# A change to a kernel

A Trainium2 kernel in Tile for eight cores. Each change is traced through the code before it is run; then its result is given, and at the end why.

## The inputs

From the reference program:

~~~python
kernel_name = 'mk_macaron_d1_jaxref_r8_64c3c9'
_drawn_inputs = setup_float32
def setup_float32(seed: int=0):
    np.random.seed(seed)
    _w = jnp.asarray
    def _L0_attn_setup():
        import jax, jax.numpy as jnp
        import numpy as np
        import math
        DIM = 128
        HEADS = 16
        DIM_K = DIM // HEADS
        SEQ = 256
        def _rope_tables(seq_len, dim):
            pos = jnp.arange(seq_len, dtype=jnp.float32)[:, None]
            freqs = jnp.exp(jnp.arange(0, dim, 2, dtype=jnp.float32) * (-math.log(10000.0) / dim))
            ang = pos * freqs
            return (jnp.cos(ang), jnp.sin(ang))
        def _apply_rope(x, cos, sin):
            even = x[..., ::2]
            odd = x[..., 1::2]
            return jnp.concatenate([even * cos - odd * sin, even * sin + odd * cos], axis=-1)
        key = jax.random.key(0)
        ks = jax.random.split(key, 6)
        B, S, D = (2, SEQ, DIM)
        scale = 1.0 / math.sqrt(D)
        return {'x': jax.random.normal(ks[0], (B, S, D), dtype=jnp.float32), 'wq': jax.random.normal(ks[1], (D, D), dtype=jnp.float32) * scale, 'wk': jax.random.normal(ks[2], (D, D), dtype=jnp.float32) * scale, 'wv': jax.random.normal(ks[3], (D, D), dtype=jnp.float32) * scale, 'wo_w': jax.random.normal(ks[4], (D, D), dtype=jnp.float32) * scale, 'wo_b': jax.random.normal(ks[5], (D,), dtype=jnp.float32) * 0.01}
    _L0_attn_in = _L0_attn_setup()
    def _L0_ffn_setup():
        import jax, jax.numpy as jnp
        import numpy as np
        E = 16
        K = 4
        B, S, H, I = (4, 128, 128, 256)
        key = jax.random.key(0)
        k0, k1, k2, k3 = jax.random.split(key, 4)
        scale = 0.02
        return {'hidden_states': jax.random.normal(k0, (B, S, H), jnp.float32), 'router_w': jax.random.normal(k1, (H, E), jnp.float32) * scale, 'router_b': jnp.zeros((E,), jnp.float32), 'w1': jax.random.normal(k2, (E, H, I), jnp.float32) * scale, 'b1': jnp.zeros((E, I), jnp.float32), 'w2': jax.random.normal(k3, (E, I, H), jnp.float32) * scale, 'b2': jnp.zeros((E, H), jnp.float32)}
    _L0_ffn_in = _L0_ffn_setup()
    _d = {'L0_attn_x': _L0_attn_in['x'], 'L0_attn_wq': _L0_attn_in['wq'], 'L0_attn_wk': _L0_attn_in['wk'], 'L0_attn_wv': _L0_attn_in['wv'], 'L0_attn_wo_w': _L0_attn_in['wo_w'], 'L0_attn_wo_b': _L0_attn_in['wo_b'], 'L0_ffn_router_w': _L0_ffn_in['router_w'], 'L0_ffn_router_b': _L0_ffn_in['router_b'], 'L0_ffn_w1': _L0_ffn_in['w1'], 'L0_ffn_b1': _L0_ffn_in['b1'], 'L0_ffn_w2': _L0_ffn_in['w2'], 'L0_ffn_b2': _L0_ffn_in['b2']}
    _x0 = _d['L0_attn_x']
    _d['L0_attn_x'] = jax.random.normal(jax.random.fold_in(jax.random.key(0), 1), (1, 2048, 128), dtype=_x0.dtype)
    del _x0
    return _d
def setup_float32(seed=0):
    import zlib
    import numpy as np
    out = dict(_drawn_inputs(seed))
    spreads = {'L0_ffn_router_b': (0.0, 0.1), 'L0_ffn_b1': (0.0, 0.8), 'L0_ffn_b2': (0.0, 0.1)}
    factors = {'L0_attn_wo_b': 4.698, 'L0_ffn_w1': 2.998, 'L0_ffn_w2': 2.694}
    for name, (base, spread) in spreads.items():
        noise = np.random.default_rng([zlib.crc32(name.encode()), seed]).standard_normal(out[name].shape)
        drawn = base * np.exp(spread * noise) if base else spread * noise
        out[name] = jnp.asarray(drawn.astype(out[name].dtype))
    for name, factor in factors.items():
        out[name] = (out[name] * factor).astype(out[name].dtype)
    return out
def setup_inputs():
    return {k: jnp.asarray(v).astype(jnp.bfloat16) for k, v in setup_float32(0).items()}
~~~

## The kernel

This version passes the check below.

~~~python
import math
import numpy as np
import concourse.bass as bass
from concourse import mybir
BF = mybir.dt.bfloat16
F32 = mybir.dt.float32
U32 = mybir.dt.uint32
ALU = mybir.AluOpType
ACTF = mybir.ActivationFunctionType
AX = mybir.AxisListType
E, I, H = 16, 256, 128
NH, DK = 16, 8
KC = 128 + NH * 9
GROUPS = [list(range(8))]
def input_shard_spec():
    return {"L0_attn_x": (None, ("core_a", "core_b", "hbm"), None)}
def _rope_table():
    pos = np.arange(2048, dtype=np.float32)[:, None]
    freqs = np.exp(np.arange(0, 128, 2, dtype=np.float32) * (-math.log(10000.0) / 128)).astype(np.float32)
    ang = (pos * freqs).astype(np.float32)
    cos, sin = np.cos(ang), np.sin(ang)
    out = np.zeros((8, 128, 2, 256), np.float32)
    for r in range(8):
        for t in range(2):
            rows = r * 256 + 2 * np.arange(128) + t
            for half in range(2):
                out[r, half * 64:(half + 1) * 64, 0, t * 128:(t + 1) * 128] = cos[rows].T
                out[r, half * 64:(half + 1) * 64, 1, t * 128:(t + 1) * 128] = sin[rows].T
    return out.reshape(8, 128, 512)
def _consts():
    ident = np.eye(128, dtype=np.float32)
    mask = np.zeros((128, 4), np.float32)
    mask[np.arange(128), (np.arange(128) // 8) % 4] = 1.0
    iota = np.tile(np.arange(16, dtype=np.uint32), (128, 4)).view(np.float32)
    return np.concatenate([ident, mask, iota], axis=1)
def kernel(tc, ins, outs):
    nc = tc.nc
    x_in = ins["L0_attn_x"]
    rope_dram = nc.inline_tensor(_rope_table(), name="rope_tab")
    const_dram = nc.inline_tensor(_consts(), name="const_tab")
    from contextlib import ExitStack
    with ExitStack() as ctx:
        P = ctx.enter_context(tc.sbuf_pool(name="persist", bufs=1))
        W = ctx.enter_context(tc.sbuf_pool(name="work", bufs=2))
        HB = ctx.enter_context(tc.sbuf_pool(name="hid", bufs=6))
        SM = ctx.enter_context(tc.sbuf_pool(name="small", bufs=4))
        PB = ctx.enter_context(tc.sbuf_pool(name="probs", bufs=4))
        PSP = ctx.enter_context(tc.psum_pool(name="ps", bufs=1))
        count = [0]
        def bank(b, shape, nm, dt=F32):
            count[0] += 1
            return PSP.tile(shape, dt, name=f"{nm}_{count[0]}", offset=2048 * b)
        x_bf = P.tile([128, 2, H], BF, name="x_bf")
        cst = P.tile([128, 196], F32, name="cst")
        ident = cst[:, 0:128]
        maskj = cst[:, 128:132]
        iota4 = cst[:, 132:196].bitcast(U32).rearrange("p (j e) -> p j e", j=4)
        b1p = P.tile([128, I], BF, name="b1p")
        ind = [P.tile([128, 4, 128], BF, name=f"ind{u}") for u in range(4)]
        warm = P.tile([128, 512], BF, name="warm")
        econ = P.tile([128, 3], F32, name="econ")
        nhalf = P.tile([128, 1], F32, name="nhalf")
        w1 = [P.tile([128, 4, I], BF, name=f"w1_{j}") for j in range(4)]
        w2 = [P.tile([128, 4, I], BF, name=f"w2_{j}") for j in range(4)]
        rw = P.tile([128, E], BF, name="rw")
        rwf = P.tile([128, E], F32, name="rwf")
        identb = P.tile([128, 128], BF, name="identb")
        maskT = P.tile([128, 4, 128], BF, name="maskT")
        rb = P.tile([128, E], BF, name="rb")
        b2r = P.tile([16, H], BF, name="b2r")
        wraw = P.tile([128, 4, 128], BF, name="wraw")
        wob = P.tile([128, H], BF, name="wob")
        rope = P.tile([128, 2, 256], F32, name="rope")
        nc.vector.memset(warm[:], 0.0)
        nc.vector.memset(b1p[:], 0.0)
        nc.gpsimd.memset(nhalf[:], -0.5)
        nc.gpsimd.memset(econ[:], math.e)
        def load_w1(j, eng):
            eng.dma_start(out=w1[j][:], in_=ins["L0_ffn_w1"][4 * j:4 * j + 4, :, :].rearrange("e h i -> h e i"))
        def load_w2(j, eng):
            eng.dma_start(out=w2[j][:], in_=ins["L0_ffn_w2"][4 * j:4 * j + 4, :, :].rearrange("e (p c) h -> p e (c h)", c=2))
        def row(ap, n):
            return ap.rearrange("(o e) -> o e", o=1).broadcast_to([128, n])
        pid = nc.partition_id()
        nc.sync.dma_start(out=x_bf[:], in_=x_in[0, :, :].rearrange("(p t) h -> p t h", t=2))
        nc.scalar.dma_start(out=cst[:], in_=const_dram[:, :])
        load_w1(0, nc.sync)
        nc.scalar.dma_start(out=b1p[0:16, :], in_=ins["L0_ffn_b1"][:, :])
        nc.sync.dma_start(out=rw[:], in_=ins["L0_ffn_router_w"][:, :])
        nc.sync.dma_start(out=rb[:], in_=row(ins["L0_ffn_router_b"][:], E))
        nc.scalar.preload_act_table(ACTF.Gelu)
        load_w1(1, nc.sync)
        load_w2(0, nc.sync)
        nc.sync.dma_start(out=b2r[:], in_=ins["L0_ffn_b2"][:, :])
        load_w1(2, nc.sync)
        load_w2(1, nc.sync)
        load_w1(3, nc.sync)
        load_w2(2, nc.sync)
        load_w2(3, nc.sync)
        for u in range(4):
            nc.scalar.copy(out=ind[u][:], in_=ident[:, 4 * u:4 * u + 4].unsqueeze(2).broadcast_to([128, 4, 128]))
            if u == 1:
                nc.scalar.copy(out=rwf[:], in_=rw[:])
        nc.scalar.copy(out=identb[:], in_=ident)
        nc.scalar.copy(out=maskT[:], in_=maskj.unsqueeze(2).broadcast_to([128, 4, 128]))
        nc.sync.dma_start(out=wraw[:, 0, :], in_=ins["L0_attn_wq"][:, :])
        nc.sync.dma_start(out=wraw[:, 1, :], in_=ins["L0_attn_wk"][:, :])
        nc.sync.dma_start(out=wraw[:, 2, :], in_=ins["L0_attn_wv"][:, :])
        nc.sync.dma_start(out=wraw[:, 3, :], in_=ins["L0_attn_wo_w"][:, :])
        nc.sync.dma_start(out=rope[:].rearrange("p a b -> p (a b)"), in_=rope_dram[bass.ds(pid, 1), :, :].rearrange("o p f -> (o p) f"))
        nc.sync.dma_start(out=wob[:], in_=row(ins["L0_attn_wo_b"][:], H))
        pool_pid = nc.gpsimd.partition_id()
        pool_slot = [(pool_pid + (i + 1)) % 8 for i in range(7)]
        def warm_up(n, b):
            wps = bank(b, [128, 512], "wps")
            for _ in range(n):
                nc.tensor.matmul(wps[:], lhsT=warm[:, 0:128], rhs=warm[:], start=True, stop=True)
        warm_up(7, 7)
        def ln_stats(src):
            st = SM.tile([128, 6], F32, tag="st", name="st")
            nc.vector.bn_stats(out=st[:], in_=src)
            mv = SM.tile([128, 2], F32, tag="mv", name="mv")
            nc.vector.bn_aggr(out=mv[:], in_=st[:])
            rs = SM.tile([128, 1], F32, tag="rs", name="rs")
            ve = SM.tile([128, 1], F32, tag="ve", name="ve")
            nc.vector.tensor_scalar_add(ve[:], mv[:, 1:2], 1e-5)
            nc.gpsimd.tensor_tensor(out=rs[:], in0=ve[:], in1=nhalf[:], op=ALU.pow)
            return mv, rs
        def ln_apply(src, dst, mv, rs):
            nc.vector.tensor_scalar(out=dst, in0=src, scalar1=mv[:, 0:1], scalar2=rs[:], op0=ALU.subtract, op1=ALU.mult)
        class Moe:
            def __init__(self, t, xs, nm, ps, hps, pos, engs):
                self.t, self.xs, self.nm = t, xs, f"{nm}{t}"
                self.ps, self.hps, self.pos = ps, hps, pos
                self.xTf_copy, self.c_copy = engs
                self.hT, self.hp, self.po = {}, {}, {}
                self.xT = P.tile([128, H], BF, name=f"xT{self.nm}")
                self.acc = [P.tile([128, H], F32, name=f"acc{self.nm}_{k}") for k in range(3)]
            def pre(self):
                mv, rs = ln_stats(self.xs)
                yield
                xn = W.tile([128, H], F32, tag="xn", name="xn")
                ln_apply(self.xs, xn[:], mv, rs)
                ch = bank(self.ps, [128, 512], "ch")
                pt, pl, pc, pb = ch[:, 0:128], ch[:, 128:144], ch[0:16, 144:272], ch[:, 272:400]
                nc.tensor.transpose(out=pt, in_=xn[:], identity=ident)
                nc.vector.tensor_copy(out=self.xT[:], in_=pt)
                xTf = W.tile([128, H], F32, tag="xTf", name="xTf")
                self.xTf_copy(out=xTf[:], in_=pt)
                yield
                nc.tensor.matmul(pl, lhsT=xTf[:], rhs=rwf[:], start=True, stop=True)
                lg = SM.tile([128, E], F32, tag="lg", name="lg")
                nc.vector.tensor_tensor(out=lg[:], in0=pl, in1=rb[:], op=ALU.add)
                v8 = SM.tile([128, 8], F32, tag="v8", name="v8")
                nc.vector.max(out=v8[:], in_=lg[:])
                z = SM.tile([128, 3], F32, tag="z", name="z")
                nc.vector.tensor_tensor(out=z[:], in0=v8[:, 1:4], in1=v8[:, 0:1].broadcast_to([128, 3]), op=ALU.subtract)
                ez = P.tile([128, 4], F32, name=f"ez{self.nm}")
                nc.gpsimd.memset(ez[:, 0:1], 1.0)
                nc.gpsimd.tensor_tensor(out=ez[:, 1:4], in0=econ[:], in1=z[:], op=ALU.pow)
                i8 = SM.tile([128, 8], U32, tag="i8", name="i8")
                nc.vector.max_index(out=i8[:], in_max=v8[:], in_values=lg[:])
                eq = SM.tile([128, 4, E], F32, tag="eq", name="eq")
                nc.vector.tensor_tensor(out=eq[:], in0=iota4, in1=i8[:, 0:4].unsqueeze(2).broadcast_to([128, 4, E]), op=ALU.is_equal)
                ssum = SM.tile([128, 1], F32, tag="ssum", name="ssum")
                nc.vector.tensor_reduce(out=ssum[:], in_=ez[:], axis=AX.X, op=ALU.add)
                eqw = SM.tile([128, 4, E], F32, tag="eqw", name="eqw")
                nc.vector.tensor_tensor(out=eqw[:], in0=eq[:], in1=ez[:].unsqueeze(2).broadcast_to([128, 4, E]), op=ALU.mult)
                ri = SM.tile([128, 1], F32, tag="ri", name="ri")
                nc.vector.reciprocal(out=ri[:], in_=ssum[:])
                em = SM.tile([128, E], F32, tag="em", name="em")
                nc.vector.tensor_reduce(out=em[:], in_=eqw[:].rearrange("p j e -> p e j"), axis=AX.X, op=ALU.add)
                self.cw = P.tile([128, E], F32, name=f"cw{self.nm}")
                nc.vector.tensor_scalar(out=self.cw[:], in0=em[:], scalar1=ri[:], scalar2=0.5, op0=ALU.mult, op1=ALU.mult)
                yield
                nc.tensor.transpose(out=pc, in_=self.cw[:], identity=ident)
                cT = SM.tile([16, 128], BF, tag="cT", name="cT")
                self.c_copy(out=cT[:], in_=pc)
                yield
                nc.tensor.matmul(pb, lhsT=cT[:], rhs=b2r[:], start=True, stop=True)
                pbS = W.tile([128, H], F32, tag="pbS", name="pbS")
                self.c_copy(out=pbS[:], in_=pb)
                nc.gpsimd.tensor_tensor(out=self.acc[2][:], in0=pbS[:], in1=self.xs, op=ALU.add)
                yield
            def bias(self, u):
                hp = bank(self.hps[u], [128, 2, 4, 128], "hp")
                for c in range(2):
                    nc.tensor.matmul(hp[:, c, :, :], lhsT=b1p[:].rearrange("e (p c) -> e c p", c=2)[:, c, :],
                                     rhs=ind[u][:], start=True, stop=True, skip_group_check=True)
                self.hp[u] = hp
            def l1(self, u):
                if u not in self.hp:
                    self.bias(u)
                hp = self.hp.pop(u)
                for c in range(2):
                    for ee in range(4):
                        wt = w1[u][:, ee, :].rearrange("h (p c) -> h c p", c=2)
                        nc.tensor.matmul(hp[:, c, ee, :], lhsT=wt[:, c, :], rhs=self.xT[:], start=False, stop=True,
                                         skip_group_check=True)
                hT = HB.tile([128, 2, 4, 128], BF, tag="hT", name="hT")
                nc.scalar.activation(out=hT[:].rearrange("p c e n -> p (c e n)"), in_=hp[:].rearrange("p c e n -> p (c e n)"), func=ACTF.Gelu)
                self.hT[u] = hT
            def l2(self, u):
                hT = self.hT.pop(u)
                po = self.po[u] = bank(self.pos[u], [128, 4, H], "po")
                for ee in range(4):
                    for c in range(2):
                        nc.tensor.matmul(po[:, ee, :], lhsT=hT[:, c, ee, :], rhs=w2[u][:, ee, c * 128:(c + 1) * 128],
                                         start=(c == 0), stop=(c == 1))
            def add(self, u):
                po = self.po.pop(u)
                for ee in range(4):
                    e = 4 * u + ee
                    cw = self.cw[:, e:e + 1]
                    if ee == 3 and u < 3:
                        tmp = W.tile([128, H], F32, tag="tmp", name="tmp")
                        nc.scalar.activation(out=tmp[:], in_=po[:, ee, :], func=ACTF.Copy, scale=cw)
                        nc.gpsimd.tensor_tensor(out=self.acc[2][:], in0=self.acc[2][:], in1=tmp[:], op=ALU.add)
                        continue
                    acc = self.acc[ee % 2]
                    if u == 0 and ee < 2:
                        nc.vector.tensor_scalar(out=acc[:], in0=po[:, ee, :], scalar1=cw, scalar2=None, op0=ALU.mult)
                    else:
                        nc.vector.scalar_tensor_tensor(out=acc[:], in0=po[:, ee, :], scalar=cw, in1=acc[:],
                                                       op0=ALU.mult, op1=ALU.add)
                    if ee == 1 and u == 3:
                        nc.vector.tensor_tensor(out=acc[:], in0=acc[:], in1=self.acc[2][:], op=ALU.add)
            def final(self, dst):
                nc.vector.tensor_tensor(out=dst, in0=self.acc[0][:], in1=self.acc[1][:], op=ALU.add)
        def step(g, n=1):
            for _ in range(n):
                next(g, None)
        wT = P.tile([128, 6, 128], BF, name="wT")
        def prep_weights():
            pw = bank(7, [128, 4, 128], "pw", BF)
            for i in range(4):
                nc.tensor.transpose(out=pw[:, i, :], in_=wraw[:, i, :], identity=identb[:])
            yield
            for i in range(2):
                pt = pw[:, i, :].rearrange("p (e two) -> p two e", two=2)
                for half in range(2):
                    nc.scalar.copy(out=wT[:, 2 * i, 64 * half:64 * half + 64], in_=pt[:, half, :])
                nc.scalar.mul(wT[:, 2 * i + 1, 0:64], pt[:, 1, :], -1.0)
                nc.scalar.copy(out=wT[:, 2 * i + 1, 64:128], in_=pt[:, 0, :])
            nc.scalar.copy(out=wT[:, 4:6, :], in_=pw[:, 2:4, :])
        x1 = [P.tile([128, H], F32, name=f"x1_{t}") for t in range(2)]
        kv_own = [P.tile([128, KC], BF, name=f"kv_own{t}") for t in range(2)]
        kv_rem = [P.tile([128, 8, KC], BF, name=f"kv_rem{t}") for t in range(2)]
        kv_ord = [[P.tile([128, KC], BF, name=f"kv_ord{t}_{i}") for i in range(7)] for t in range(2)]
        qm = [P.tile([128, 4, 128], BF, name=f"qm{t}") for t in range(2)]
        for t in range(2):
            nc.gpsimd.memset(kv_own[t][:, 128:KC], 1.0)
        def heads(ap, d):
            return ap.rearrange("p (h d) -> p h d", h=NH)
        def qkv(t, cc):
            mv, rs = ln_stats(x1[t][:])
            xn = W.tile([128, H], BF, tag="xnb", name="xnb")
            ln_apply(x1[t][:], xn[:], mv, rs)
            ps = bank(6, [128, 2, 512], "qkvps")
            pt = ps[:, 0, 0:64].bitcast(BF)
            pk = ps[:, 0, 128:384].rearrange("p (a n) -> p a n", a=2)
            pv_ = ps[:, 0, 384:512]
            pq = ps[:, 1, 0:256].rearrange("p (a n) -> p a n", a=2)
            nc.tensor.transpose(out=pt, in_=xn[:], identity=identb[:])
            xT2 = W.tile([128, H], BF, tag="xT2", name="xT2")
            nc.vector.tensor_copy(out=xT2[:], in_=pt)
            yield
            for ab in range(2):
                nc.tensor.matmul(pk[:, ab, :], lhsT=wT[:, 2 + ab, :], rhs=xT2[:], start=True, stop=True)
            nc.tensor.matmul(pv_, lhsT=xT2[:], rhs=wT[:, 4, :], start=True, stop=True)
            for ab in range(2):
                nc.tensor.matmul(pq[:, ab, :], lhsT=wT[:, ab, :], rhs=xT2[:], start=True, stop=True)
            nc.scalar.copy(out=heads(kv_own[t][:, 128:KC], 9)[:, :, 0:8], in_=heads(pv_, 8))
            t1 = W.tile([128, 2, 128], F32, tag="t1", name="t1")
            nc.vector.tensor_tensor(out=t1[:], in0=pk, in1=rope[:, :, t * 128:(t + 1) * 128], op=ALU.mult)
            nc.vector.tensor_tensor(out=kv_own[t][:, 0:128], in0=t1[:, 0, :], in1=t1[:, 1, :], op=ALU.add)
            recv = cc.sems[t]
            inc = cc.remote_dma_broadcast_einops(kv_rem[t][:], kv_own[t][:], remote_sem=recv, repeat="R p f -> S p R f")
            cc.wait_inc(recv, inc, acquire=[kv_rem[t][:]])
            t2 = W.tile([128, 2, 128], F32, tag="t2", name="t2")
            nc.vector.tensor_tensor(out=t2[:], in0=pq, in1=rope[:, :, t * 128:(t + 1) * 128], op=ALU.mult)
            qT = W.tile([128, 128], BF, tag="qT", name="qT")
            nc.vector.tensor_tensor(out=qT[:], in0=t2[:, 0, :], in1=t2[:, 1, :], op=ALU.add)
            nc.vector.tensor_tensor(out=qm[t][:], in0=qT[:].unsqueeze(1).broadcast_to([128, 4, 128]), in1=maskT[:], op=ALU.mult)
            yield
        def reorder(t):
            for i in range(7):
                nc.gpsimd.tensor_copy(out=kv_ord[t][i][:], in_=kv_rem[t][:, bass.ds(pool_slot[i], 1), :].rearrange("p o f -> p (o f)"))
        scale = 1.0 / math.sqrt(DK)
        att = [P.tile([128, H], BF, name=f"att{t}") for t in range(2)]
        x2 = [P.tile([128, H], F32, name=f"x2_{t}") for t in range(2)]
        xw = [P.tile([128, H], F32, name=f"xw_{t}") for t in range(2)]
        class Attn:
            lag = []
            turn = 0
            def __init__(self, qt):
                self.qt = qt
                self.pv = bank(4 + qt, [128, NH, 9], "pv")
                self.n = 0
            def half(self, src):
                half, kT, vv = self.n % 2, src[:, 0:128], heads(src[:, 128:KC], 9)
                first, last = self.n == 0, self.n == 31
                self.n += 1
                sc = bank((0, 2, 6)[Attn.turn % 3], [128, 2, 4, 128], "sc")
                Attn.turn += 1
                for gg in range(2):
                    g = 2 * half + gg
                    nc.tensor.matmul(sc[:, gg, :, :], lhsT=kT[32 * g:32 * g + 32, :], rhs=qm[self.qt][32 * g:32 * g + 32, :, :], start=True, stop=True)
                pr = PB.tile([128, 8, 128], BF, tag="pr", name="pr")
                nc.scalar.activation(out=pr[:], in_=sc[:].rearrange("p a b c -> p (a b) c"), func=ACTF.Exp, scale=scale)
                def pv():
                    for hh in range(8):
                        h = 8 * half + hh
                        nc.tensor.matmul(self.pv[:, h, :], lhsT=pr[:, hh, :], rhs=vv[:, h, :], start=(first and hh == 0), stop=(last and hh == 7), skip_group_check=True)
                Attn.lag.append(pv)
                while len(Attn.lag) > 2:
                    Attn.lag.pop(0)()
            @staticmethod
            def drain():
                while Attn.lag:
                    Attn.lag.pop(0)()
        def post(qt, at):
            pv = at.pv
            rc = SM.tile([128, NH], F32, tag="rc", name="rc")
            nc.vector.reciprocal(out=rc[:], in_=pv[:, :, 8])
            nc.vector.tensor_tensor(out=heads(att[qt][:], 8), in0=pv[:, :, 0:8], in1=rc[:].unsqueeze(2).broadcast_to([128, NH, DK]), op=ALU.mult)
            yield
            ps = bank(4 + qt, [128, 512], "wops")
            pt, po = ps[:, 0:64].bitcast(BF), ps[:, 64:192]
            nc.tensor.transpose(out=pt, in_=att[qt][:], identity=identb[:])
            aT = W.tile([128, H], BF, tag="aT", name="aT")
            nc.vector.tensor_copy(out=aT[:], in_=pt)
            yield
            nc.tensor.matmul(po, lhsT=aT[:], rhs=wT[:, 5, :], start=True, stop=True)
            nc.vector.tensor_tensor(out=x2[qt][:], in0=po, in1=xw[qt][:], op=ALU.add)
            yield
        ET = mybir.EngineType
        ctx.enter_context(tc.manual_schedule(engines={ET.PE, ET.Activation, ET.Pool, ET.SP}))
        act, dve = nc.scalar.copy, nc.vector.tensor_copy
        mA = Moe(0, x_bf[:, 0, :], "a", 6, (0, 2, 4, 0), (4, 5, 4, 5), (act, act))
        mB = Moe(1, x_bf[:, 1, :], "a", 7, (2, 0, 2, 0), (4, 5, 4, 5), (act, act))
        gA, gB = mA.pre(), mB.pre()
        step(gA)
        step(gB)
        mA.bias(0)
        step(gA)
        step(gB)
        mA.bias(1)
        mA.l1(0)
        step(gA)
        mA.l1(1)
        step(gB)
        mA.l1(2)
        mA.l1(3)
        mB.l1(0)
        step(gA)
        mA.l2(0)
        step(gA)
        mA.add(0)
        mB.l1(1)
        step(gB)
        mA.l2(1)
        mA.add(1)
        step(gB)
        mB.l1(2)
        mA.l2(2)
        mA.add(2)
        pw = prep_weights()
        step(pw)
        mA.l2(3)
        mA.add(3)
        mA.final(x1[0][:])
        mB.l1(3)
        step(pw)
        with tc.collective(replica_groups=GROUPS, shared_outs=[kv_rem[0][:], kv_rem[1][:]], sems=2) as cc:
            qA, qB = (qkv(t, cc) for t in range(2))
            mB.l2(0)
            mB.l2(1)
            step(qA)
            mB.add(0)
            step(qA)
            mB.add(1)
            mB.l2(2)
            mB.add(2)
            mB.l2(3)
            mB.add(3)
            mB.final(x1[1][:])
            a0 = Attn(0)
            a0.half(kv_own[0])
            a0.half(kv_own[0])
            step(qB)
            reorder(0)
            step(qB)
            reorder(1)
        for t in range(2):
            nc.gpsimd.tensor_tensor(out=xw[t][:], in0=x1[t][:], in1=wob[:], op=ALU.add)
        for i in range(7):
            a0.half(kv_ord[0][i])
            a0.half(kv_ord[0][i])
        a0.half(kv_own[1])
        a0.half(kv_own[1])
        for i in range(7):
            a0.half(kv_ord[1][i])
            a0.half(kv_ord[1][i])
        a1 = Attn(1)
        mA = Moe(0, x2[0][:], "b", 4, (2, 6, 0, 2), (4, 6, 7, 4), (dve, dve))
        mB = Moe(1, x2[1][:], "b", 5, (0, 2, 0, 2), (6, 7, 4, 6), (dve, act))
        def rest(m, t, at):
            yield from post(t, at)
            yield from m.pre()
        rA, rB = rest(mA, 0, a0), rest(mB, 1, a1)
        srcs = [kv_own[0], kv_own[1]] + [kv_ord[t][i] for t in range(2) for i in range(7)]
        for i, src in enumerate(srcs):
            a1.half(src)
            a1.half(src)
            if i >= 1:
                step(rA)
        for _ in rA:
            pass
        warm_up(2, 4)
        mA.l1(0)
        Attn.lag.pop(0)()
        mA.l1(1)
        Attn.drain()
        y = [P.tile([128, H], BF, name=f"y{t}") for t in range(2)]
        yall = [P.tile([128, 8, H], BF, name=f"yall{t}") for t in range(2)]
        with tc.collective(replica_groups=GROUPS, shared_outs=[yall[0][:], yall[1][:]], sems=2) as cc:
            def send(t):
                inc = cc.remote_dma_broadcast_einops(yall[t][:], y[t][:], remote_sem=cc.sems[t], repeat="R p f -> S p R f")
                cc.wait_inc(cc.sems[t], inc, acquire=[yall[t][:]])
            step(rB)
            mA.l1(2)
            step(rB)
            step(rB)
            mA.l1(3)
            step(rB)
            mA.l2(0)
            mA.add(0)
            mA.l2(1)
            step(rB)
            mA.add(1)
            mB.l1(0)
            step(rB)
            mA.l2(2)
            mA.add(2)
            mB.l1(1)
            mA.l2(3)
            mA.add(3)
            mA.final(y[0][:])
            mB.l1(2)
            step(rB)
            mB.l2(0)
            step(rB)
            send(0)
            mB.add(0)
            mB.l1(3)
            mB.l2(1)
            mB.add(1)
            mB.l2(2)
            mB.add(2)
            mB.l2(3)
            mB.add(3)
            mB.final(y[1][:])
            send(1)
        for t in range(2):
            nc.sync.dma_start(out=outs[0][0, :, :].rearrange("(r p t) h -> t p r h", r=8, t=2)[t], in_=yall[t][:])
~~~

## The check

Each version is built for the chip and then run in the instruction-level simulator with its race detector on. The run must end, and the outputs must be finite and agree with the reference within bounds. A version can fail by a data race, a semaphore race, a deadlock, NaN or inf, wrong values, a read of memory that it has not written, or a refusal by the build. The simulator fills memory that was never written with NaN and refuses most reads of bytes that still belong to an earlier tile. Tile gives a tile its slot at its first write; tiles of one tag take their slots in the order in which the code first writes them, while other ready work may be reordered; a deadlock over slots is found when the kernel is built.

## Change 1, to the kernel above

~~~diff
--- before.py
+++ after.py
@@ -43,6 +43,7 @@
         P = ctx.enter_context(tc.sbuf_pool(name="persist", bufs=1))
         W = ctx.enter_context(tc.sbuf_pool(name="work", bufs=2))
         HB = ctx.enter_context(tc.sbuf_pool(name="hid", bufs=6))
+        JB = ctx.enter_context(tc.sbuf_pool(name="hidj", bufs=10))
         SM = ctx.enter_context(tc.sbuf_pool(name="small", bufs=4))
         PB = ctx.enter_context(tc.sbuf_pool(name="probs", bufs=4))
         PSP = ctx.enter_context(tc.psum_pool(name="ps", bufs=1))
@@ -56,7 +57,8 @@
         maskj = cst[:, 128:132]
         iota4 = cst[:, 132:196].bitcast(U32).rearrange("p (j e) -> p j e", j=4)
         b1p = P.tile([128, I], BF, name="b1p")
-        ind = [P.tile([128, 4, 128], BF, name=f"ind{u}") for u in range(4)]
+        b1T = P.tile([128, 2, E], F32, name="b1T")
+        ind = [P.tile([128, 4, 128], BF, name=f"ind{u}") for u in range(3)]
         warm = P.tile([128, 512], BF, name="warm")
         econ = P.tile([128, 3], F32, name="econ")
         nhalf = P.tile([128, 1], F32, name="nhalf")
@@ -83,30 +85,25 @@
             return ap.rearrange("(o e) -> o e", o=1).broadcast_to([128, n])
         pid = nc.partition_id()
         nc.sync.dma_start(out=x_bf[:], in_=x_in[0, :, :].rearrange("(p t) h -> p t h", t=2))
-        nc.scalar.dma_start(out=cst[:], in_=const_dram[:, :])
+        nc.scalar.dma_start(out=b1p[0:16, :], in_=ins["L0_ffn_b1"][:, :])
+        nc.sync.dma_start(out=cst[:], in_=const_dram[:, :])
+        for i, n in enumerate(("wq", "wk", "wv", "wo_w")):
+            nc.scalar.dma_start(out=wraw[:, i, :], in_=ins["L0_attn_" + n][:, :])
         load_w1(0, nc.sync)
-        nc.scalar.dma_start(out=b1p[0:16, :], in_=ins["L0_ffn_b1"][:, :])
         nc.sync.dma_start(out=rw[:], in_=ins["L0_ffn_router_w"][:, :])
         nc.sync.dma_start(out=rb[:], in_=row(ins["L0_ffn_router_b"][:], E))
         nc.scalar.preload_act_table(ACTF.Gelu)
         load_w1(1, nc.sync)
+        load_w1(2, nc.sync)
         load_w2(0, nc.sync)
         nc.sync.dma_start(out=b2r[:], in_=ins["L0_ffn_b2"][:, :])
-        load_w1(2, nc.sync)
+        load_w1(3, nc.sync)
         load_w2(1, nc.sync)
-        load_w1(3, nc.sync)
         load_w2(2, nc.sync)
         load_w2(3, nc.sync)
-        for u in range(4):
+        nc.vector.tensor_copy(out=identb[:], in_=ident)
+        for u in range(3):
             nc.scalar.copy(out=ind[u][:], in_=ident[:, 4 * u:4 * u + 4].unsqueeze(2).broadcast_to([128, 4, 128]))
-            if u == 1:
-                nc.scalar.copy(out=rwf[:], in_=rw[:])
-        nc.scalar.copy(out=identb[:], in_=ident)
-        nc.scalar.copy(out=maskT[:], in_=maskj.unsqueeze(2).broadcast_to([128, 4, 128]))
-        nc.sync.dma_start(out=wraw[:, 0, :], in_=ins["L0_attn_wq"][:, :])
-        nc.sync.dma_start(out=wraw[:, 1, :], in_=ins["L0_attn_wk"][:, :])
-        nc.sync.dma_start(out=wraw[:, 2, :], in_=ins["L0_attn_wv"][:, :])
-        nc.sync.dma_start(out=wraw[:, 3, :], in_=ins["L0_attn_wo_w"][:, :])
         nc.sync.dma_start(out=rope[:].rearrange("p a b -> p (a b)"), in_=rope_dram[bass.ds(pid, 1), :, :].rearrange("o p f -> (o p) f"))
         nc.sync.dma_start(out=wob[:], in_=row(ins["L0_attn_wo_b"][:], H))
         pool_pid = nc.gpsimd.partition_id()
@@ -115,7 +112,7 @@
             wps = bank(b, [128, 512], "wps")
             for _ in range(n):
                 nc.tensor.matmul(wps[:], lhsT=warm[:, 0:128], rhs=warm[:], start=True, stop=True)
-        warm_up(7, 7)
+        warm_up(6, 7)
         def ln_stats(src):
             st = SM.tile([128, 6], F32, tag="st", name="st")
             nc.vector.bn_stats(out=st[:], in_=src)
@@ -129,12 +126,12 @@
         def ln_apply(src, dst, mv, rs):
             nc.vector.tensor_scalar(out=dst, in0=src, scalar1=mv[:, 0:1], scalar2=rs[:], op0=ALU.subtract, op1=ALU.mult)
         class Moe:
-            def __init__(self, t, xs, nm, ps, hps, pos, engs):
+            def __init__(self, t, xs, nm, xT, ps, hps, pos, engs):
                 self.t, self.xs, self.nm = t, xs, f"{nm}{t}"
                 self.ps, self.hps, self.pos = ps, hps, pos
                 self.xTf_copy, self.c_copy = engs
-                self.hT, self.hp, self.po = {}, {}, {}
-                self.xT = P.tile([128, H], BF, name=f"xT{self.nm}")
+                self.hT, self.hp, self.po, self.added = {}, {}, {}, 0
+                self.xT = xT[:, t * 128:(t + 1) * 128]
                 self.acc = [P.tile([128, H], F32, name=f"acc{self.nm}_{k}") for k in range(3)]
             def pre(self):
                 mv, rs = ln_stats(self.xs)
@@ -144,7 +141,7 @@
                 ch = bank(self.ps, [128, 512], "ch")
                 pt, pl, pc, pb = ch[:, 0:128], ch[:, 128:144], ch[0:16, 144:272], ch[:, 272:400]
                 nc.tensor.transpose(out=pt, in_=xn[:], identity=ident)
-                nc.vector.tensor_copy(out=self.xT[:], in_=pt)
+                nc.vector.tensor_copy(out=self.xT, in_=pt)
                 xTf = W.tile([128, H], F32, tag="xTf", name="xTf")
                 self.xTf_copy(out=xTf[:], in_=pt)
                 yield
@@ -195,54 +192,68 @@
                 for c in range(2):
                     for ee in range(4):
                         wt = w1[u][:, ee, :].rearrange("h (p c) -> h c p", c=2)
-                        nc.tensor.matmul(hp[:, c, ee, :], lhsT=wt[:, c, :], rhs=self.xT[:], start=False, stop=True,
+                        nc.tensor.matmul(hp[:, c, ee, :], lhsT=wt[:, c, :], rhs=self.xT, start=False, stop=True,
                                          skip_group_check=True)
                 hT = HB.tile([128, 2, 4, 128], BF, tag="hT", name="hT")
                 nc.scalar.activation(out=hT[:].rearrange("p c e n -> p (c e n)"), in_=hp[:].rearrange("p c e n -> p (c e n)"), func=ACTF.Gelu)
-                self.hT[u] = hT
+                self.hT[u] = [[hT[:, c, ee, :] for c in range(2)] for ee in range(4)]
             def l2(self, u):
                 hT = self.hT.pop(u)
                 po = self.po[u] = bank(self.pos[u], [128, 4, H], "po")
                 for ee in range(4):
                     for c in range(2):
-                        nc.tensor.matmul(po[:, ee, :], lhsT=hT[:, c, ee, :], rhs=w2[u][:, ee, c * 128:(c + 1) * 128],
+                        nc.tensor.matmul(po[:, ee, :], lhsT=hT[ee][c], rhs=w2[u][:, ee, c * 128:(c + 1) * 128],
                                          start=(c == 0), stop=(c == 1))
             def add(self, u):
                 po = self.po.pop(u)
+                self.added += 1
                 for ee in range(4):
                     e = 4 * u + ee
                     cw = self.cw[:, e:e + 1]
-                    if ee == 3 and u < 3:
+                    if ee == 3 and self.added < 4:
                         tmp = W.tile([128, H], F32, tag="tmp", name="tmp")
                         nc.scalar.activation(out=tmp[:], in_=po[:, ee, :], func=ACTF.Copy, scale=cw)
                         nc.gpsimd.tensor_tensor(out=self.acc[2][:], in0=self.acc[2][:], in1=tmp[:], op=ALU.add)
                         continue
                     acc = self.acc[ee % 2]
-                    if u == 0 and ee < 2:
+                    if self.added == 1 and ee < 2:
                         nc.vector.tensor_scalar(out=acc[:], in0=po[:, ee, :], scalar1=cw, scalar2=None, op0=ALU.mult)
                     else:
                         nc.vector.scalar_tensor_tensor(out=acc[:], in0=po[:, ee, :], scalar=cw, in1=acc[:],
                                                        op0=ALU.mult, op1=ALU.add)
-                    if ee == 1 and u == 3:
+                    if ee == 1 and self.added == 4:
                         nc.vector.tensor_tensor(out=acc[:], in0=acc[:], in1=self.acc[2][:], op=ALU.add)
             def final(self, dst):
                 nc.vector.tensor_tensor(out=dst, in0=self.acc[0][:], in1=self.acc[1][:], op=ALU.add)
+        def joint(ms, xT, e, b):
+            u, ee = e // 4, e % 4
+            hp = bank(b, [128, 2, 256], "hj")
+            hT = JB.tile([128, 2, 256], BF, tag="hj", name="hj")
+            for c in range(2):
+                nc.tensor.matmul(hp[:, c, :], lhsT=w1[u][:, ee, :].rearrange("h (p c) -> h c p", c=2)[:, c, :], rhs=xT[:], start=True, stop=True)
+            for c in range(2):
+                nc.scalar.activation(out=hT[:, c, :], in_=hp[:, c, :], func=ACTF.Gelu, bias=b1T[:, c, e:e + 1])
+            for m in ms:
+                m.hT.setdefault(u, []).append([hT[:, c, m.t * 128:(m.t + 1) * 128] for c in range(2)])
         def step(g, n=1):
             for _ in range(n):
                 next(g, None)
         wT = P.tile([128, 6, 128], BF, name="wT")
         def prep_weights():
-            pw = bank(7, [128, 4, 128], "pw", BF)
+            pw = bank(5, [128, 6, 128], "pw", BF)
+            for c in range(2):
+                nc.tensor.transpose(out=pw[:, 4 + c, :], in_=b1p[:].rearrange("e (p c) -> e c p", c=2)[:, c, :], identity=identb[:])
             for i in range(4):
                 nc.tensor.transpose(out=pw[:, i, :], in_=wraw[:, i, :], identity=identb[:])
+            nc.scalar.copy(out=b1T[:], in_=pw[:, 4:6, 0:E])
             yield
             for i in range(2):
                 pt = pw[:, i, :].rearrange("p (e two) -> p two e", two=2)
-                for half in range(2):
-                    nc.scalar.copy(out=wT[:, 2 * i, 64 * half:64 * half + 64], in_=pt[:, half, :])
-                nc.scalar.mul(wT[:, 2 * i + 1, 0:64], pt[:, 1, :], -1.0)
-                nc.scalar.copy(out=wT[:, 2 * i + 1, 64:128], in_=pt[:, 0, :])
+                nc.vector.tensor_copy(out=wT[:, 2 * i, :].rearrange("p (two e) -> p two e", two=2), in_=pt)
+                nc.vector.tensor_scalar(out=wT[:, 2 * i + 1, 0:64], in0=pt[:, 1, :], scalar1=-1.0, scalar2=None, op0=ALU.mult)
+                nc.vector.tensor_copy(out=wT[:, 2 * i + 1, 64:128], in_=pt[:, 0, :])
             nc.scalar.copy(out=wT[:, 4:6, :], in_=pw[:, 2:4, :])
+            yield
         x1 = [P.tile([128, H], F32, name=f"x1_{t}") for t in range(2)]
         kv_own = [P.tile([128, KC], BF, name=f"kv_own{t}") for t in range(2)]
         kv_rem = [P.tile([128, 8, KC], BF, name=f"kv_rem{t}") for t in range(2)]
@@ -252,24 +263,27 @@
             nc.gpsimd.memset(kv_own[t][:, 128:KC], 1.0)
         def heads(ap, d):
             return ap.rearrange("p (h d) -> p h d", h=NH)
-        def qkv(t, cc):
+        def qkv(t, cc, qb):
             mv, rs = ln_stats(x1[t][:])
             xn = W.tile([128, H], BF, tag="xnb", name="xnb")
             ln_apply(x1[t][:], xn[:], mv, rs)
-            ps = bank(6, [128, 2, 512], "qkvps")
-            pt = ps[:, 0, 0:64].bitcast(BF)
-            pk = ps[:, 0, 128:384].rearrange("p (a n) -> p a n", a=2)
-            pv_ = ps[:, 0, 384:512]
-            pq = ps[:, 1, 0:256].rearrange("p (a n) -> p a n", a=2)
+            pt = bank(qb[0], [128, 128], "qkvt", BF)[:]
             nc.tensor.transpose(out=pt, in_=xn[:], identity=identb[:])
             xT2 = W.tile([128, H], BF, tag="xT2", name="xT2")
             nc.vector.tensor_copy(out=xT2[:], in_=pt)
             yield
+            kv = bank(qb[0], [128, 512], "kvps")
+            pk, pv_ = kv[:, 0:256].rearrange("p (a n) -> p a n", a=2), kv[:, 256:384]
             for ab in range(2):
                 nc.tensor.matmul(pk[:, ab, :], lhsT=wT[:, 2 + ab, :], rhs=xT2[:], start=True, stop=True)
             nc.tensor.matmul(pv_, lhsT=xT2[:], rhs=wT[:, 4, :], start=True, stop=True)
-            for ab in range(2):
-                nc.tensor.matmul(pq[:, ab, :], lhsT=wT[:, ab, :], rhs=xT2[:], start=True, stop=True)
+            def q_mm():
+                pq = bank(qb[1], [128, 2, 128], "qps")
+                for ab in range(2):
+                    nc.tensor.matmul(pq[:, ab, :], lhsT=wT[:, ab, :], rhs=xT2[:], start=True, stop=True)
+                return pq
+            if qb[1] != qb[0]:
+                pq = q_mm()
             nc.scalar.copy(out=heads(kv_own[t][:, 128:KC], 9)[:, :, 0:8], in_=heads(pv_, 8))
             t1 = W.tile([128, 2, 128], F32, tag="t1", name="t1")
             nc.vector.tensor_tensor(out=t1[:], in0=pk, in1=rope[:, :, t * 128:(t + 1) * 128], op=ALU.mult)
@@ -277,8 +291,11 @@
             recv = cc.sems[t]
             inc = cc.remote_dma_broadcast_einops(kv_rem[t][:], kv_own[t][:], remote_sem=recv, repeat="R p f -> S p R f")
             cc.wait_inc(recv, inc, acquire=[kv_rem[t][:]])
+            if qb[1] == qb[0]:
+                yield
+                pq = q_mm()
             t2 = W.tile([128, 2, 128], F32, tag="t2", name="t2")
-            nc.vector.tensor_tensor(out=t2[:], in0=pq, in1=rope[:, :, t * 128:(t + 1) * 128], op=ALU.mult)
+            nc.vector.tensor_tensor(out=t2[:], in0=pq[:], in1=rope[:, :, t * 128:(t + 1) * 128], op=ALU.mult)
             qT = W.tile([128, 128], BF, tag="qT", name="qT")
             nc.vector.tensor_tensor(out=qT[:], in0=t2[:, 0, :], in1=t2[:, 1, :], op=ALU.add)
             nc.vector.tensor_tensor(out=qm[t][:], in0=qT[:].unsqueeze(1).broadcast_to([128, 4, 128]), in1=maskT[:], op=ALU.mult)
@@ -337,53 +354,58 @@
         ET = mybir.EngineType
         ctx.enter_context(tc.manual_schedule(engines={ET.PE, ET.Activation, ET.Pool, ET.SP}))
         act, dve = nc.scalar.copy, nc.vector.tensor_copy
-        mA = Moe(0, x_bf[:, 0, :], "a", 6, (0, 2, 4, 0), (4, 5, 4, 5), (act, act))
-        mB = Moe(1, x_bf[:, 1, :], "a", 7, (2, 0, 2, 0), (4, 5, 4, 5), (act, act))
+        xT = P.tile([128, 256], BF, name="xT_a")
+        mA = Moe(0, x_bf[:, 0, :], "a", xT, 6, (0, 2), (2, 3, 2, 3), (act, act))
+        mB = Moe(1, x_bf[:, 1, :], "a", xT, 7, (4, 0), (2, 3, 2, 3), (act, act))
         gA, gB = mA.pre(), mB.pre()
+        pw = prep_weights()
         step(gA)
         step(gB)
+        nc.scalar.copy(out=rwf[:], in_=rw[:])
+        nc.gpsimd.tensor_copy(out=maskT[:], in_=maskj.unsqueeze(2).broadcast_to([128, 4, 128]))
         mA.bias(0)
         step(gA)
         step(gB)
+        step(pw)
+        mA.l1(0)
         mA.bias(1)
-        mA.l1(0)
         step(gA)
         mA.l1(1)
         step(gB)
-        mA.l1(2)
-        mA.l1(3)
-        mB.l1(0)
+        step(pw)
+        for e in range(8, 12):
+            joint((mA, mB), xT, e, (4, 5, 0, 1)[e % 4])
         step(gA)
         mA.l2(0)
+        mA.add(0)
+        joint((mA, mB), xT, 12, 4)
         step(gA)
-        mA.add(0)
-        mB.l1(1)
-        step(gB)
         mA.l2(1)
         mA.add(1)
+        joint((mA, mB), xT, 13, 5)
         step(gB)
-        mB.l1(2)
         mA.l2(2)
         mA.add(2)
-        pw = prep_weights()
-        step(pw)
+        joint((mA, mB), xT, 14, 0)
+        joint((mA, mB), xT, 15, 1)
+        step(gB)
+        mB.l2(2)
+        mB.l1(0)
         mA.l2(3)
         mA.add(3)
         mA.final(x1[0][:])
-        mB.l1(3)
-        step(pw)
+        mB.add(2)
         with tc.collective(replica_groups=GROUPS, shared_outs=[kv_rem[0][:], kv_rem[1][:]], sems=2) as cc:
-            qA, qB = (qkv(t, cc) for t in range(2))
+            qA, qB = qkv(0, cc, (6, 7)), qkv(1, cc, (5, 5))
+            mB.l1(1)
+            mB.l2(3)
+            step(qA)
+            mB.add(3)
             mB.l2(0)
-            mB.l2(1)
             step(qA)
             mB.add(0)
-            step(qA)
+            mB.l2(1)
             mB.add(1)
-            mB.l2(2)
-            mB.add(2)
-            mB.l2(3)
-            mB.add(3)
             mB.final(x1[1][:])
             a0 = Attn(0)
             a0.half(kv_own[0])
@@ -397,14 +419,17 @@
         for i in range(7):
             a0.half(kv_ord[0][i])
             a0.half(kv_ord[0][i])
+            if i == 1:
+                step(qB)
         a0.half(kv_own[1])
         a0.half(kv_own[1])
         for i in range(7):
             a0.half(kv_ord[1][i])
             a0.half(kv_ord[1][i])
         a1 = Attn(1)
-        mA = Moe(0, x2[0][:], "b", 4, (2, 6, 0, 2), (4, 6, 7, 4), (dve, dve))
-        mB = Moe(1, x2[1][:], "b", 5, (0, 2, 0, 2), (6, 7, 4, 6), (dve, act))
+        xT = P.tile([128, 256], BF, name="xT_b")
+        mA = Moe(0, x2[0][:], "b", xT, 4, (2, 6, 0), (4, 3, 4, 3), (dve, dve))
+        mB = Moe(1, x2[1][:], "b", xT, 5, (0, 6, 0), (4, 3, 4, 3), (dve, act))
         def rest(m, t, at):
             yield from post(t, at)
             yield from m.pre()
@@ -432,34 +457,36 @@
             mA.l1(2)
             step(rB)
             step(rB)
-            mA.l1(3)
-            step(rB)
             mA.l2(0)
+            step(rB)
             mA.add(0)
+            step(rB)
             mA.l2(1)
+            joint((mA, mB), xT, 12, 2)
             step(rB)
             mA.add(1)
-            mB.l1(0)
-            step(rB)
             mA.l2(2)
             mA.add(2)
-            mB.l1(1)
+            joint((mA, mB), xT, 13, 6)
+            joint((mA, mB), xT, 14, 7)
+            joint((mA, mB), xT, 15, 2)
+            mB.l1(0)
+            step(rB)
             mA.l2(3)
             mA.add(3)
             mA.final(y[0][:])
+            send(0)
+            mB.l1(1)
+            mB.l2(3)
+            step(rB)
+            mB.add(3)
+            mB.l2(0)
+            mB.add(0)
             mB.l1(2)
-            step(rB)
-            mB.l2(0)
-            step(rB)
-            send(0)
-            mB.add(0)
-            mB.l1(3)
             mB.l2(1)
             mB.add(1)
             mB.l2(2)
             mB.add(2)
-            mB.l2(3)
-            mB.add(3)
             mB.final(y[1][:])
             send(1)
         for t in range(2):
~~~

### Trace

1. Hunks, in order.
 - Pool `hidj` is added: 10 slots of [128,2,256] BF (1 KiB each).
 - `b1T` [128,2,16] F32 is added; `ind` goes from 4 tiles to 3.
 - DMA order changes: `cst` moves to sync, `wraw` and `b1p` are issued from scalar. `identb` moves to vector; the `rwf` and `maskT` copies move later.
 - `warm_up(6, 7)` replaces 7 matmuls.
 - `Moe` takes a shared `xT` [128,256]; `added` counts calls of `add`; `hT` becomes a nested list.
 - `joint` is new: one expert for both token tiles, one PSUM bank, bias in the Gelu.
 - `prep_weights` uses bank 5, has 6 transposes and an added `yield`.
 - `qkv` takes banks `qb`: (6,7) or (5,5).
 - The phase a schedule is rewritten, a third `step(qB)` enters the attention loop, and the phase b schedule is rewritten.

2. `b1T`. `pw[:, 4 + c, :]` is the transpose of `b1p` viewed as `e c p`, so column e of partition p holds b1[e, 2p+c]. `nc.scalar.copy(out=b1T[:], in_=pw[:, 4:6, 0:E])` keeps 16 columns. The w1 view `"h (p c) -> h c p"` gives hidden unit 2p+c on partition p, which matches `bias=b1T[:, c, e:e + 1]`. Rows 16 to 127 of `b1p` are zeroed by the memset. `pw` is 6*128*2 = 1536 bytes, inside one 2048-byte bank; each transpose is unit step and even, the form the Trainium skill's PSUM page gives as landing at its own addresses.

3. `joint`. `hp` is 2*256*4 = 2048 bytes, one bank. Both matmuls use `start=True` in that bank; the second clears written-bits of the first, but neither half is accumulated into later, and the PSUM page says only bits are cleared, not data. The output of 256 columns is legal. Lists: experts 8, 9, 10, 11 append to `hT[2]` in order, and 12 to 15 to `hT[3]`, so `hT[ee][c]` selects the right expert.

4. Does `ind[3]` still get used? `bias(u)` runs for u = 0, 1 in phase a and 0, 1, 2 in phase b, because `l1(3)` is gone. `hps` has 2 and 3 entries in those phases, so every index exists.

5. Is `xT` complete before the first joint? In phase a, second steps of gA and gB write columns 0:128 and 128:256, both before `for e in range(8, 12)`. In phase b, rB runs three steps of `post`, then pre step 1 and pre step 2 (the fifth step) before `mA.l2(1)` and `joint(..., 12, 2)`. Both halves are written; this closes.

6. Phase a banks. `pw` holds bank 5 until the second `step(pw)`; joint 9 takes bank 5 afterwards. mA's `hp` tiles use 0-1 and 2-3; joints 10 and 11 take 0 and 1 after the Gelu of `mA.l1(0)`. `mA.l2(0)` takes bank 2 after the Gelu of `mA.l1(1)`. `mB.l1(0)` takes 4-5 after joints 12 and 13; `mB.l1(1)` takes 0-1 after 14 and 15. `mB.l2(2)` takes bank 2 after `mA.add(2)`, `mB.l2(3)` bank 3 after `mA.add(3)`, `mB.l2(0)` bank 2 after `mB.add(2)`, `mB.l2(1)` bank 3 after `mB.add(3)`. Each releasing reader stands earlier in the code, so no slot cycle shows.

7. qkv. For qB with (5,5), three steps are needed: transpose, k/v and send, then q. Calls: two in the collective and one at `i == 1`. `qm[1]` is first read by a1, after that loop. `kvps` takes bank 5 after the DVE copy to `xT2`. Closed.

8. The counted `add`. The old tests on `u` become tests on `self.added`. mA's order is 0, 1, 2, 3; mB's in phase a is 2, 3, 0, 1. On the first call, acc[0] and acc[1] are written by `tensor_scalar`; on the fourth, acc[2] is folded in. But on the first three calls, ee = 3 runs
 `nc.gpsimd.tensor_tensor(out=self.acc[2][:], in0=self.acc[2][:], in1=tmp[:], op=ALU.add)`,
 which reads acc[2]. Its only initial write is in `pre`:
 `nc.gpsimd.tensor_tensor(out=self.acc[2][:], in0=pbS[:], in1=self.xs, op=ALU.add)`,
 between the fourth and the fifth yield. Is the fifth step always taken before the first `add`?

9. The four Moe instances.
 - mB phase a: steps 1 and 2 at the start, 3 after `mA.l1(1)`, 4 after joint 13, 5 after joint 15; first `add` is `mB.add(2)`, later. Fine.
 - mA phase b: `for _ in rA: pass` exhausts it. Fine.
 - mB phase b: eight steps are needed (3 of `post`, 5 of `pre`). Step 8 stands after `mB.l2(3)` and before `mB.add(3)`. Fine.
 - mA phase a: step 1 first; step 2 after `mA.bias(0)`; step 3 after `mA.bias(1)`; step 4 after the loop over experts 8 to 11. Then `mA.l2(0)`, `mA.add(0)`, `joint(..., 12, 4)`, and only then step 5.

10. Recheck of step 9 against the yields of `pre`: (1) after `ln_stats`, (2) after the `xTf` copy, (3) after `cw`, (4) after `cT`, (5) after acc[2]. Step 4 thus ends after `self.c_copy(out=cT[:], in_=pc)`; the matmul `pb`, `pbS` and the write of acc[2] belong to step 5. The passing order was `mA.l2(0)`, `step(gA)`, `mA.add(0)`; the diff lifts `mA.add(0)` above that `step(gA)`.

11. Consequence. In `mA.add(0)`, added = 1, ee = 3, so the Pool instruction reads `acca0_2` [128,128] F32 before any instruction has written it. Pool is in `manual_schedule`, so it keeps code order; Tile's dependencies also follow the order of the code and would make the step 5 write wait as a later writer. No schedule brings the initial write forward. Tile `acca0_2` gets its slot with this very instruction, whose input is the unwritten slot, NaN in the simulator.

12. What follows if nothing stopped at the read: step 5 overwrites acc[2] with pbS + x, so the NaN would vanish and mA would lose expert 3's weighted term for the tokens that chose it. That would be wrong values, but later than the read.

13. Remaining places. Phase b banks: `mA.l2` uses 4 and 3, `joint` 12 uses 2 after the Gelu of `mA.l1(0)`, 13 and 14 use 6 and 7 after `mA.l1(1)`, 15 uses 2 after joint 12's Gelu; `mB.l1(1)` takes 6-7 after 13 and 14. `hidj` sees 8 tiles then 4 against 10 slots, with the first 8 long consumed. `send(0)` follows `mA.final(y[0][:])`. Nothing further fails here.

14. Weighing. The one fault is certain on every schedule: `mA.add(0)` reads acc[2] before its initialisation. It is met in the first block. The forecast is a read of never-written memory, ahead of the wrong values it would leave behind.

Verdict before the run: it reads memory that it has not written, or goes out of bounds (chance of passing: 3 in 100).

### Result

The version read memory that it had not written, or went out of bounds.

~~~text
concourse.bass_interp.WorkerFailure: Worker process crashed during simulation: 1 (exit code 1), 2 (exit code 1), 3 (exit code 1), 4 (exit code 1), 5 (exit code 1), 6 (exit code 1), 7 (exit code 1), 8 (exit code 1)
Worker 1 raised RuntimeError: Attempt to read data for sbuf tensor acca0_2_223 (id: 65) accessed memory that's uninitialized
(The other workers' errors are in this exception's `raised`, and on stderr.)
~~~

## Trying a fix

Step 11 of the trace found this fault. The message's `acca0_2_223` is phase a mA's `acc[2]`, read by the Pool add in `mA.add(0)` before the fifth `step(gA)` writes it. All 8 workers failed; the quoted error is Worker 1's. The repair restores that step before the add.

~~~diff
--- before.py
+++ after.py
@@ -378,7 +378,7 @@
         step(gA)
         mA.l2(0)
+        step(gA)
         mA.add(0)
         joint((mA, mB), xT, 12, 4)
-        step(gA)
         mA.l2(1)
         mA.add(1)
~~~

The fifth step of `pre` now writes `acc[2]` before the first `add` reads it, and needs only `cT` from the fourth step. Bank 6 stays with mA's `ch` tile until then, and no tile is added. The other three Moe instances already finish `pre` first. The remaining risk is a fault later in the rewritten schedule, in the banks or in `qkv`, which the first block's failure hid; recounting the banks and both collectives shows none. Chance of passing: 88 in 100.

The patched version passed the check.

The run confirms the order: with the fifth `step(gA)` ahead of `mA.add(0)` the patched version passes, and no second fault shows. It was not run on a chip. The patch cures the fault, since `acc[2]` starts from its real value. It gives up one placement of the change: expert 12's joint matmuls and Gelus no longer stand ahead of the `pb` matmul and the `pbS` copy. The code shows no other place to mend.

## Why change 1 failed

The rule is the check's: no read of unwritten memory. In the passing kernel the same accumulate line stood, protected by `step(gA)` between `mA.l2(0)` and `mA.add(0)`.

The result on a chip would be wrong too, by the code: the later step 5 would overwrite `acc[2]` with `pbS + xs`, dropping expert 3's weighted output for the first tile's tokens. Not run.

The trace in hindsight. The forecast of the trace was right, and steps 8 to 11 decided it.

Step 9 holds at "eight steps are needed (3 of `post`, 5 of `pre`). Step 8 stands after `mB.l2(3)`". After `a1`, rB is stepped three times before `mA.l2(0)`, then twice before `mA.l2(1)`, once after the joint of expert 12, once after `mB.l1(0)`; the step after `mB.l2(3)` is indeed the eighth, so the count holds on recount. The patched version leaves that schedule as it was and passes.

Step 13 holds too at "8 tiles then 4": phase a makes 4 plus 4 = 8 `hidj` tiles and phase b 4, a total of 12 against 10 slots.

To carry over. When a schedule of generator steps is reordered, count for each instance which step holds the first write of an accumulator, and check that every read of it, a read-modify-write included, is traced after that write.
